# A change to a kernel

A Trainium2 kernel in raw Bass. Each change is traced through the code before it is run; then its result is given, and at the end why.

## The inputs

The reference program's inputs, by name, type and shape:

~~~text
L0_attn_a_inputs_q: float32 [8, 512, 256]
L0_attn_a_Wq: float32 [256, 256]
L0_attn_a_bq: float32 [256]
L0_attn_a_Wk: float32 [256, 256]
L0_attn_a_bk: float32 [256]
L0_attn_a_Wv: float32 [256, 256]
L0_attn_a_bv: float32 [256]
L0_attn_a_Wo: float32 [256, 256]
L0_attn_a_bo: float32 [256]
L0_attn_b_in_proj_w: float32 [1024, 256]
L0_attn_b_conv_w: float32 [512, 512, 4]
L0_attn_b_conv_b: float32 [512]
L0_attn_b_dt_w: float32 [512, 512]
L0_attn_b_dt_b: float32 [512]
L0_attn_b_A_log: float32 [512, 16]
L0_attn_b_D: float32 [512]
L0_attn_b_B_w: float32 [16, 512]
L0_attn_b_C_w: float32 [16, 512]
L0_attn_b_out_w: float32 [256, 512]
L0_ffn_Wr: float32 [256, 8]
L0_ffn_br: float32 [8]
L0_ffn_W1: float32 [8, 256, 512]
L0_ffn_b1: float32 [8, 512]
L0_ffn_W2: float32 [8, 512, 256]
L0_ffn_b2: float32 [8, 256]
~~~

## The kernel

This version passes the check below. Parts that the changes do not touch are left out, as marked.

~~~python
from contextlib import ExitStack
import concourse.bass as bass
from concourse import mybir
P = 128
BATCH, SEQ, D = 8, 512, 256
TOK = BATCH * SEQ
NCH = TOK // P
CPB = SEQ // P
KD = D // P
HEAD = 16
HPT = P // HEAD
E, HID = 8, 512
KH = HID // P
DI, NS, TAPS = 512, 16, 4
KI = DI // P
TILES = NCH + E - 1
TURNS = TILES // 2
# ... lines 18 to 23 stand in the diff
I32 = mybir.dt.int32
U32 = mybir.dt.uint32
# ... lines 26 to 28 left out
ds = bass.DynSlice
RC, RA, AHEAD = 2, 5, 3
# ... lines 31 to 64 stand in the diff
RING, WR = 4, 4
EARLY = 8
# ... lines 67 to 73 left out
Z_LAST, Y_LAST, OUT_LAST = (7, 4, 7, 4), (5, 0, 1, 7), (2, 3, 6, 4)
def h_buffers():
    free, use = [0.0] * 7, []
# ... lines 77 to 86 left out
V_TOK, V_PMAX, NV = 0, 1, 2
ROW = D + 2
# ... lines 89 to 98 left out
def build(nc, T):
    with ExitStack() as ctx:
        sems = {}
        def S(name):
            if name not in sems:
                sems[name] = ctx.enter_context(nc.semaphore(name))
            return sems[name]
# ... lines 106 to 110 left out
        mean, rstd, pmax = scales[:, :, 0], scales[:, :, 1], vals[:, :, V_PMAX]
        cst = sb("cst", [P, C_ALL])
        stats = sb("stats", [P, NCH, 6])
        nw = [sb(f"nw{i}", [P, NCH]) for i in range(4)]
# ... lines 115 to 118 left out
        tapw = sb("tapw", [P, TAPS, KD, DI])
# ... lines 120 to 124 left out
        mvec = sb("mvec", [P, 3, KI])
# ... lines 126 to 155 left out
        a_xt = s.take(KD * SEQ).rearrange("p (k t) -> p k t", k=KD)
        a_eq = s.take(KD * SEQ).rearrange("p (k t) -> p k t", k=KD)
        a_rq = s.take(KD * SEQ).rearrange("p (k t) -> p k t", k=KD)
        a_qf = s.take(KD * SEQ).rearrange("p (k t) -> p k t", k=KD)
# ... lines 160 to 165 left out
        a_ot = s.take(KD * SEQ).rearrange("p (k t) -> p k t", k=KD)
# ... lines 167 to 170 left out
        f_xt = [s.take(KD * SEQ).rearrange("p (k t) -> p k t", k=KD) for _ in range(2)]
# ... lines 172 to 196 left out
        u_raw = [s.take(KI * SEQ) for _ in range(2)]
        m_u = [u.rearrange("p (k t) -> p k t", k=KI) for u in u_raw]
        m_dt = [s.take(KI * SEQ).rearrange("p (k t) -> p k t", k=KI) for _ in range(2)]
        m_sz = s.take(KI * SEQ).rearrange("p (k t) -> p k t", k=KI)
        m_xt = [s.take(KD * (SEQ + PAD)).rearrange("p (k t) -> p k t", k=KD) for _ in range(2)]
        m_wt = [s.take(CPB * DI).rearrange("p (c d) -> p c d", c=CPB) for _ in range(2)]
        m_dbt = [s.take(CPB * DI).rearrange("p (c d) -> p c d", c=CPB) for _ in range(2)]
        m_a = [s.take(SEQ) for _ in range(RA)]
# ... lines 205 to 210 stand in the diff
        halves = [[w.rearrange("p c d -> p (c d)")[:, i * KD * SEQ:(i + 1) * KD * SEQ].rearrange("p (k t) -> p k t", k=KD)
# ... lines 212 to 217 stand in the diff
        ps = [ctx.enter_context(nc.psum_tensor(f"ps{i}", [P, 512], F32)) for i in range(8)]
        xs = [nc.dram_tensor(f"rows{r}", (TOK + 1, ROW), F32, kind="Internal").ap() for r in range(2)]
        c_rows = [nc.dram_tensor(f"c_rows{i}", (NS, SEQ), F32, kind="Internal").ap() for i in range(2)]
# ... lines 221 to 227 stand in the diff
            return 16 * (LINKS * (i // NS) + (i % NS - 2) // 2 + 1)
        def z_bank(b, o):
            return ps[(Z_LAST if b == BATCH - 1 else Z_BANK)[o]]
        def dt_bank(n, o):
            return ps[DT_BANK[o] if n else DT_FIRST[o]]
# ... lines 233 to 240 left out
        def _(sp):
# ... lines 242 to 251 left out
            sp.dma_start(mvec[:, :, :], T["mvec"]).then_inc(S("ld_m"), 16)
            def store_rows(r, b):
                at = kept(b) if r else b * CPB
                sp.dma_start(xs[r][b * SEQ:(b + 1) * SEQ, 0:D].rearrange("(c p) d -> p c d", p=P),
                             x[:, at:at + CPB, :]).then_inc(S(f"f{r}_rows"), 16)
            def scales_out(r):
                half = RING * SEQ
                sp.wait_ge(S("f_scales"), r + 1)
                for i in range(2):
                    lo = half * (i ^ r)
                    sp.dma_start(xs[r][lo:lo + half, D:ROW].rearrange("(c p) v -> p c v", p=P),
# ... lines 263 to 283 left out
            for k in range(TAPS - 1):
                send_tap(k)
            send_w1(0)
            send_tap(TAPS - 1)
            sp.wait_ge(S("f0_st0"), 16 * (TURNS + 1))
            sp.wait_ge(S("f0_st1"), 16 * TURNS)
            for b in range(BATCH):
                sp.dma_start(x[:, b * CPB:(b + 1) * CPB, :],
                             x_mid[b * SEQ:(b + 1) * SEQ].rearrange("(c p) d -> p c d", p=P))\
# ... lines 293 to 297 left out
            for b in range(BATCH):
                sp.wait_ge(S("m_cst"), 16 * (b + 1))
                for n in range(NS):
# ... lines 301 to 305 left out
                        store_c(b + 1)
# ... lines 307 to 320 stand in the diff
                    if b == BATCH - 1 and n == NS - 2:
# ... lines 322 to 327 stand in the diff
                            sp.wait_ge(S("m_y0"), KI * (BATCH - 1))
                        sp.dma_start(staged[k], xs[1][k * SEQ:(k + 1) * SEQ, 0:D].rearrange("(c p) d -> p c d", p=P))\
                            .then_inc(S(f"ld_back{k // 2}"), 16)
# ... lines 331 to 335 left out
            sp.wait_ge(S("f1_st0"), 16 * (TURNS + 1))
            sp.wait_ge(S("f1_st1"), 16 * TURNS)
        @block.gpsimd
        def _(g):
# ... lines 340 to 344 left out
            for r in range(2):
                g.dma_start(xs[r][TOK:TOK + 1], zero_row[0:1, :]).then_inc(S("row_zeroed"), 16)
            def a_bias(b):
                g.wait_ge(S("a_xn"), b + 1)
                xv = x[:, ds(CPB * b, CPB) if not isinstance(b, int) else slice(CPB * b, CPB * b + CPB), :]
                g.tensor_tensor(xv, xv, bo.unsqueeze(1).to_broadcast([P, CPB, D]), ALU.add).then_inc(S("a_bias"), 1)
# ... lines 351 to 354 left out
            def gather(r, j):
                g.indirect_dma_start(out=t_x[j % XB], out_offset=None, in_=xs[r],
                                     in_offset=bass.IndirectOffsetOnAxis(ap=idx[:, j:j + 1], axis=0))\
                    .then_inc(S(f"f_x{j % XB}"), 16)
            def send_tiles(r):
# ... lines 360 to 365 left out
                for j in range(TILES):
                    k, par = j // 2, j % 2
                    g.wait_ge(S(f"f{r}_y{par}"), k + 1)
                    g.indirect_dma_start(out=x_mid if r == 0 else T["out"].rearrange("b s d -> (b s) d"),
# ... lines 370 to 374 left out
            send_tiles(0)
# ... lines 376 to 391 stand in the diff
                g.wait_ge(S("m_scan"), KI * (i + 1))
                g.wait_ge(S(f"m_cl{i % RC}"), 16 * (i // RC + 1))
                g.tensor_tensor(h, h, m_c[i % RC].unsqueeze(1).to_broadcast([P, KI, SEQ]), ALU.mult)\
                    .then_inc(S("m_cp"), 1)
            def add_on(i):
                first = i - i % NS + i % 2
                g.wait_ge(S("m_cp"), i + 1)
                if i - 2 > first:
                    g.wait_ge(S(f"m_chain{i % 2}"), chained(i - 2))
                g.dma_start(m_h[H[first]], m_h[H[i]], accum_op=ALU.add).then_inc(S(f"m_chain{i % 2}"), 16)
            for i in range(BATCH * NS - 1):
                c_product(i)
                if i % NS in NORM_AFTER and i // NS < BATCH - 2:
                    for c in range(CPB):
                        if i % NS == NORM_AFTER[c]:
# ... lines 407 to 412 stand in the diff
            send_tiles(1)
        @block.scalar
        def _(a):
# ... lines 416 to 432 left out
            def attention(b, before, more):
# ... lines 434 to 436 left out
                for k in range(KD):
                    a.activation(a_eq[:, k, :], ps[2 + k][:, :], ACT.Exp, bias=bq[:, k:k + 1])
                    last = a.activation(a_rq[:, k, :], ps[2 + k][:, :], ACT.Relu, bias=bq[:, k:k + 1])
# ... lines 440 to 491 left out
            def tap_copy(n):
                a.wait_ge(S("tap_mm"), n + 1)
                a.activation(tapw[:, n // KD, n % KD, :], ps[n % 2][:, :], ACT.Copy).then_inc(S("tapw"), 1)
            def feed(r):
                a.wait_ge(S("f_lg"), 2 * r + 1)
                a.activation(r_ex, r_lg, ACT.Exp).then_inc(S("f_ex"), 1)
                if r == 0:
# ... lines 499 to 504 left out
                    a.activation(mvec[:, 1, :], mvec[:, 1, :], ACT.Copy, scale=0.5).then_inc(S("m_aexp"), 1)
# ... lines 506 to 511 left out
                def relu(e, par, n):
                    a.wait_ge(S(f"f{r}_ht{par}"), n + 1)
                    a.wait_ge(S(f"f{r}_ymm{par}"), n)
                    for k in range(KH):
                        last = a.activation(t_ht[par][:, k, :], ps[4 + par][:, k * P:(k + 1) * P], ACT.Relu,
                                            bias=b1t[:, row(e), k:k + 1].rearrange("p a b -> p (a b)"))
# ... lines 518 to 537 left out
            for n in range(4, KD * TAPS):
                tap_copy(n)
            def m_norm(n, c):
                if c == 0:
                    a.wait_ge(S("m_stat0"), min(n, 1) + 1)
# ... lines 543 to 566 stand in the diff
                    a.wait_ge(S("m_cst"), 16 * n)
                a.activation(m_bc[0:2 * NS, :], ps[BC_BANK][0:2 * NS, :], ACT.Copy).then_inc(S("m_bchi"), 1)
            def m_utevac(n, o):
                a.wait_ge(S("m_utr"), KI * n + o + 1)
                a.activation(m_wt[n % 2][:, :, o * P:(o + 1) * P],
                             ps[UT_BANK[o]][:, :].rearrange("p (c d) -> p c d", c=CPB), ACT.Copy)\
                    .then_inc(S("m_utc"), 1)
            def m_thevac(n, o):
                dt = dt_bank(n, o)[:, :]
                a.wait_ge(S("m_dmm"), KI * n + o + 1)
                a.activation(dt, dt, ACT.Tanh, bias=mvec[:, 1, o:o + 1], scale=0.5).then_inc(S("m_th"), 1)
# ... lines 578 to 580 left out
                    a.wait_ge(S("m_omm"), 2 * b)
                a.activation(m_sz[:, o, :], z_bank(b, o)[:, :], ACT.Tanh, scale=0.5).then_inc(S("m_zth"), 1)
# ... lines 583 to 594 stand in the diff
                b, n, k = g // SLOTS, g % SLOTS // KI, g % KI
                if n == 0:
# ... lines 597 to 601 left out
            def m_input(i, c):
                b, n = i // NS, i % NS
                if n == 0 and c == 0:
                    a.wait_ge(S("m_wt"), KI * (b + 1))
                    a.wait_ge(S("m_btc"), b + 1)
                if i >= 2:
                    a.wait_ge(S("m_tr"), KI * (i - 1))
                a.activation(m_dbt[i % 2][:, c, :], m_wt[b % 2][:, c, :], ACT.Copy, bias=1e-6,
# ... lines 610 to 616 stand in the diff
                    m_bchi(n)
                if q in TH_AT:
                    m_thevac(n, TH_AT.index(q))
                if n < BATCH - 1 and q in XTC_AT:
                    m_xtcopy(n + 1, XTC_AT.index(q))
            a.wait_ge(S("m_zero"), 2)
            a.wait_ge(S("m_stat0"), 1)
# ... lines 624 to 626 left out
            for k in range(KD):
                m_xtcopy(0, k)
# ... lines 629 to 635 stand in the diff
                m_thevac(0, o)
                if o == 2:
# ... lines 638 to 641 left out
            for c in range(XN):
# ... lines 643 to 645 left out
            for c in range(XN, CPB):
# ... lines 647 to 649 left out
            for b in range(BATCH):
                for q in range(SLOTS):
# ... lines 652 to 656 left out
                    if b and q in SKIP_AT:
                        m_skip(b - 1, SKIP_AT.index(q))
# ... lines 659 to 668 left out
                    if q in zth_at:
                        m_zevac(b, zth_at.index(q))
# ... lines 671 to 676 left out
        def _(v):
# ... lines 678 to 686 left out
            def layer_norm_scales(lo=0, hi=NCH, done=0):
                me, m2e, mo, m2o = [stats[:, lo:hi, i] for i in (1, 2, 4, 5)]
# ... lines 689 to 809 left out
            v.scalar_tensor_tensor(out=wr[:, :, :], in0=ps[0][:, 0:E].unsqueeze(1).to_broadcast([P, KD, E]), scalar=-1.0 / D,
                                   in1=wr[:, :, :], op0=ALU.mult, op1=ALU.add).then_inc(S("weights"), 1)
            a_normalise(BATCH - 1)
            a_update(BATCH - 1)
            def feed(r, updated, n_updated):
# ... lines 815 to 829 left out
                v.tensor_tensor(lg, lg, top, ALU.subtract).then_inc(S("f_lg"), 1)
                link(v.tensor_tensor(eq, eq, cst[:, C_DESC:C_DESC + E].unsqueeze(1).to_broadcast([P, NCH, E]), ALU.mult))
                link(v.tensor_reduce(r_m2, eq, AX.X, ALU.max))
                v.tensor_tensor(r_oh.rearrange("p (e c) -> p c e", e=E), eq, r_m2.unsqueeze(2).to_broadcast([P, NCH, E]), ALU.is_equal)\
# ... lines 834 to 841 left out
                link(v.tensor_tensor_scan(out=r_te, data0=ones[:, 0:E], data1=r_tl, initial=0.0,
                                          op0=ALU.mult, op1=ALU.add))
                v.tensor_scalar(r_tc, r_te, CEIL, None, ALU.add)
                link(v.scalar_tensor_tensor(out=total[:, :, 0], in0=r_te, scalar=-1.0, in1=r_tl, op0=ALU.add,
                                            op1=ALU.subtract))
                link(v.tensor_tensor_scan(out=r_cum, data0=cst[:, C_RST:C_RST + E * RUN], data1=ps[6][:, 0:E * RUN],
                                          initial=0.0, op0=ALU.mult, op1=ALU.add))
                v.wait_ge(S("by_ones"), 3 * r + 3)
                link(v.tensor_tensor(pm, rank, cum[:, :, 0:NCH], ALU.add))
                link(v.tensor_tensor(pm, pm, oh, ALU.mult))
# ... lines 852 to 854 left out
                v.scalar_tensor_tensor(out=r_pf, in0=r_hi, scalar=-CEIL, in1=r_pf, op0=ALU.add, op1=ALU.subtract)\
# ... lines 856 to 858 left out
                for i in range(NCH // GROUP):
# ... lines 860 to 862 left out
                    v.tensor_tensor(r_lo[i % 2], cst[:, C_LANE:C_LANE + P].unsqueeze(1).to_broadcast([P, GROUP, P]),
                                    r_pf[:, cs].unsqueeze(2).to_broadcast([P, GROUP, P]), ALU.is_equal)
                    link(v.tensor_tensor(r_h[i % 2], iota.unsqueeze(1).to_broadcast([P, GROUP, COLS]),
                                         r_hi[:, cs].unsqueeze(2).to_broadcast([P, GROUP, COLS]), ALU.is_equal))
                    v.tensor_tensor(r_val[i % 2], r_h[i % 2].unsqueeze(2).to_broadcast([P, GROUP, NV, COLS]),
                                    vals[:, cs, :].unsqueeze(3).to_broadcast([P, GROUP, NV, COLS]), ALU.mult)\
                        .then_inc(S("f_hot"), 1)
                c2 = r_cmp2.rearrange("p (j e) -> p j e", e=E)
                link(v.tensor_tensor(c2, iota.unsqueeze(2).to_broadcast([P, COLS, E]),
                                     r_tc.unsqueeze(1).to_broadcast([P, COLS, E]), ALU.is_ge))
# ... lines 873 to 878 left out
                def norm(k, par):
                    j = 2 * k + par
                    uses = r * ((TILES - j % XB + XB - 1) // XB) + j // XB + 1
                    v.wait_ge(S(f"f_x{j % XB}"), 16 * uses)
# ... lines 883 to 889 stand in the diff
                                     min_val=0, max_val=E - 1)
                    v.wait_ge(S(f"f{r}_ymm{par}"), k + 1)
# ... lines 892 to 901 stand in the diff
                norm(0, 0)
                norm(0, 1)
                for k in range(TURNS):
                    norm(k + 1, 0)
                    bias(k, 0)
                    if k < TURNS - 1:
                        norm(k + 1, 1)
                    result(k, 0)
                    bias(k, 1)
                    result(k, 1)
                bias(TURNS, 0)
                result(TURNS, 0)
            feed(0, "a_xupd", BATCH)
            v.wait_ge(S("ld_mid0"), 16)
            def m_stats(lo, hi):
                first_stats(lo, hi)
                v.scalar_tensor_tensor(out=nw[2][:, lo:hi], in0=mean[:, lo:hi], scalar=-1.0, in1=rstd[:, lo:hi],
                                       op0=ALU.mult, op1=ALU.mult).then_inc(S("m_stat0"), 1)
            m_stats(0, CPB)
            v.wait_ge(S("m_aexp"), 3)
            link(v.tensor_scalar(far[:, :], a_neg[:, :, :].rearrange("p k s -> p (k s)"), -2.5, None, ALU.is_lt))
# ... lines 923 to 928 stand in the diff
            def m_btcopy(n):
                v.wait_ge(S("m_btr"), n + 1)
                v.tensor_copy(m_bt[n % 2][:, :, :], ps[BT_BANK][:, :].rearrange("p (c j) -> p c j", c=CPB)[:, :, 0:NS])\
                    .then_inc(S("m_btc"), 1)
            def m_weigh(n, o):
                w = m_wt[n % 2][:, :, o * P:(o + 1) * P]
                v.wait_ge(S("m_dtr"), KI * n + o + 1)
                v.wait_ge(S("m_utc"), KI * n + o + 1)
                dt = (ps[DTT_BANK[o]] if n else dt_bank(n, o))[:, :].rearrange("p (c d) -> p c d", c=CPB)
                v.scalar_tensor_tensor(out=w, in0=dt, scalar=0.5, in1=w, op0=ALU.mult, op1=ALU.mult).then_inc(S("m_wt"), 1)
            def m_gate(b, o):
                v.wait_ge(S("m_zth"), KI * b + o + 1)
                v.scalar_tensor_tensor(out=m_sz[:, o, :], in0=m_sz[:, o, :], scalar=1.0,
                                       in1=z_bank(b, o)[:, :], op0=ALU.add, op1=ALU.mult).then_inc(S("m_sz"), 1)
            def m_add_even(b, k):
                v.wait_ge(S("m_chain0"), 16 * LINKS * (b + 1))
                v.wait_ge(S("m_y0"), KI * b + k + 1)
                y = ps[Y_BANK[k]][:, :]
                v.tensor_tensor(y, y, m_h[H[NS * b]][:, k, :], ALU.add).then_inc(S("m_add0"), 1)
            def m_add_odd(b, k):
                v.wait_ge(S("m_chain1"), 16 * LINKS * (b + 1))
                v.wait_ge(S("m_add0"), KI * b + k + 1)
                y = ps[Y_BANK[k]][:, :]
                v.tensor_tensor(y, y, m_h[H[NS * b + 1]][:, k, :], ALU.add).then_inc(S("m_add1"), 1)
            def m_final(b, k):
                v.wait_ge(S("m_add1"), KI * b + k + 1)
                v.wait_ge(S("m_sz"), KI * b + k + 1)
                v.scalar_tensor_tensor(out=m_sz[:, k, :], in0=ps[Y_BANK[k]][:, :], scalar=0.5, in1=m_sz[:, k, :],
                                       op0=ALU.mult, op1=ALU.mult).then_inc(S("m_y"), 1)
            def m_update(b, h, bank):
# ... lines 959 to 972 stand in the diff
                    m_btcopy(n)
                if q in WT_AT:
                    m_weigh(n, WT_AT.index(q))
            def m_scan(g, clip):
# ... lines 977 to 988 left out
                v.tensor_tensor_scan(out=h[:, k, :], data0=m_a[g % RA], data1=ps[SCAN_BANK[g % 3]][:, :],
                                     initial=0.0, op0=ALU.mult, op1=ALU.add).then_inc(S("m_scan"), 1)
            def m_last_product(k):
# ... lines 992 to 994 left out
                return v.tensor_tensor(h, h, c_end, ALU.mult)
# ... lines 996 to 999 left out
            def m_last_skip(k):
                v.wait_ge(S("m_ysum"), k + 1)
                v.scalar_tensor_tensor(out=ps[Y_LAST[k]][:, :], in0=m_u[(BATCH - 1) % 2][:, k, :], scalar=mvec[:, 2, k:k + 1],
                                       in1=ps[Y_LAST[k]][:, :], op0=ALU.mult, op1=ALU.add).then_inc(S("m_y0"), 1)
# ... lines 1004 to 1007 left out
            def m_last_final(k):
                v.wait_ge(S("m_add1"), KI * (BATCH - 1) + k + 1)
                v.wait_ge(S("m_sz"), KI * (BATCH - 1) + k + 1)
                v.scalar_tensor_tensor(out=m_sz[:, k, :], in0=ps[Y_LAST[k]][:, :], scalar=0.5, in1=m_sz[:, k, :],
                                       op0=ALU.mult, op1=ALU.mult).then_inc(S("m_y"), 1)
# ... lines 1013 to 1018 stand in the diff
                v.wait_ge(S("m_xupd"), 2 * (BATCH - 1) + c + 1)
                v.bn_stats(out=stats[:, place(BATCH - 1) + c, :], in_=x[:, kept(BATCH - 1) + c, :]).then_inc(S("m_stat"), 1)
            def m_close(b, q):
                for k in range(KI):
                    if q == ADD_AT[0][k]:
                        m_add_even(b, k)
                for k in range(KI):
                    if q == ADD_AT[1][k]:
                        m_add_odd(b, k)
                for k in range(KI):
                    if q == FINAL_AT[k]:
                        m_final(b, k)
            def m_all(clip):
                for b in range(BATCH):
                    for q in range(SLOTS):
# ... lines 1034 to 1038 left out
                        if b and q in UPDATE_AT:
                            m_update(b - 1, UPDATE_AT.index(q), OUT_BANK[UPDATE_AT.index(q)])
                        if b and q in STAT_AT:
                            m_stat(b - 1, STAT_AT.index(q))
                        gate_at = GATE_END if b == BATCH - 1 else GATE_AT
                        if q in gate_at:
                            m_gate(b, gate_at.index(q))
# ... lines 1046 to 1074 left out
        def _(t):
# ... lines 1076 to 1153 left out
            def x_turn(r, i):
                b = FEED_ORDER[r][i]
                if r == 0:
                    t.wait_ge(S("a_xadd"), b + 1)
# ... lines 1158 to 1165 stand in the diff
                        t.wait_ge(S("m_wt"), KI * BATCH)
                    elif i < IN_LAST:
                        t.wait_ge(S("f_raw"), BATCH + i)
                    else:
                        t.wait_ge(S("m_scan"), SLOTS * BATCH)
                for c in range(CPB):
# ... lines 1172 to 1178 stand in the diff
                t.wait_ge(S("f_xt"), BATCH * r + i + 1)
                for c in range(CPB):
# ... lines 1181 to 1202 left out
            def tap(k, d):
                t.wait_ge(S(f"ld_cw{k}"), 16 if k else 32)
                n = KD * k + d
                if n >= 2:
                    t.wait_ge(S("tapw"), n - 1)
# ... lines 1208 to 1214 left out
            def feed(r):
# ... lines 1216 to 1238 left out
                if r == 0:
# ... lines 1240 to 1246 stand in the diff
                        last = turned(ps[par][:, k * P:(k + 1) * P], t_n[par], k, 0)
# ... lines 1248 to 1251 left out
                def first(j, par, n):
# ... lines 1253 to 1273 left out
                first(0, 0, 0)
                for i in range(H):
                    even = expert(2 * i)
                    first(2 * i + 1, 1, i)
# ... lines 1278 to 1280 left out
                    first(2 * i + 2, 0, i + 1)
# ... lines 1282 to 1286 left out
            for n in range(4, KD * TAPS):
                tap(n // KD, n % KD)
            t.wait_ge(S("tapw"), TAPS * KD)
            def m_turn(n, c):
                t.wait_ge(S("m_xn"), CPB * n + c + 1)
                if n == 1 and c == 0:
                    t.wait_ge(S("m_utc"), KI)
                if n and c == 0:
                    t.wait_ge(S("m_btc"), n)
                if n >= 2 and c == 0:
                    t.wait_ge(S("m_wt"), KI * (n - 1) + 3)
# ... lines 1298 to 1316 stand in the diff
                for c in range(CPB):
                    last = t.transpose(ps[UT_BANK[o]][:, c * P:(c + 1) * P], m_u[n % 2][:, o, c * P:(c + 1) * P], ident)
                last.then_inc(S("m_utr"), 1)
# ... lines 1320 to 1328 stand in the diff
            def m_dtmm(n, o, k):
                if n == 0:
                    t.wait_ge(S("m_u"), k + 1)
                elif k == 0:
                    if o == 0:
                        t.wait_ge(S("m_u"), KI * (n + 1))
                    if o < 2:
                        t.wait_ge(S("m_utc"), KI * n + 3 + o)
                    if o >= 2:
                        t.wait_ge(S("m_wt"), KI * n + o - 1)
                mm = t.matmul(dt_bank(n, o)[:, :], dtw[:, k, o * P:(o + 1) * P], m_u[n % 2][:, k, :],
                              start=(k == 0), stop=(k == KI - 1))
                if k == KI - 1:
                    mm.then_inc(S("m_dmm"), 1)
            def m_bturn(n):
                t.wait_ge(S("m_bchi"), n + 1)
                for c in range(CPB):
                    last = t.transpose(ps[BT_BANK][:, c * P:c * P + 2 * NS], m_bc[0:2 * NS, c * P:(c + 1) * P],
                                       ident[0:2 * NS, 0:2 * NS])
                last.then_inc(S("m_btr"), 1)
            def m_dturn(n, o):
                t.wait_ge(S("m_dt1"), KI * n + o + 1)
                for c in range(CPB):
                    last = t.transpose((ps[DTT_BANK[o]] if n else dt_bank(n, o))[:, c * P:(c + 1) * P], m_dt[n % 2][:, o, c * P:(c + 1) * P], ident)
                last.then_inc(S("m_dtr"), 1)
            def m_zmm(b, o, k):
# ... lines 1355 to 1364 left out
                mm = t.matmul(z_bank(b, o)[:, :], zw[:, k, o * P:(o + 1) * P], m_xt[b % 2][:, k, PAD:],
                              start=(k == 0), stop=(k == KD - 1))
                if k == KD - 1:
                    mm.then_inc(S("m_zmm"), 1)
            def m_out(b, h, i):
                if i == 0:
                    t.wait_ge(S("m_y"), KI * (b + 1))
                    t.wait_ge(S("m_sz"), KI * (b + 1))
                c, k = 2 * h + i // KI, i % KI
                mm = t.matmul(ps[OUT_BANK[h]][:, (c % 2) * D:(c % 2) * D + D], m_sz[:, k, c * P:(c + 1) * P],
                              outw[:, k, :], start=(k == 0), stop=(k == KI - 1))
                if i == 2 * KI - 1:
                    mm.then_inc(S("m_omm"), 1)
            def m_spread(g):
# ... lines 1379 to 1384 left out
                    last = turned(ps[SCAN_BANK[g % 3]][:, c * P:(c + 1) * P], m_dbt[g // KI % 2][:, c, :], k, c)
# ... lines 1386 to 1392 stand in the diff
                        m_uturn(n, o)
                for k in range(KI):
                    if q == BC_AT[k]:
# ... lines 1396 to 1404 left out
                for c in range(CPB):
                    if n < BATCH - 1 and q == XT_AT[c]:
# ... lines 1407 to 1416 left out
            def y_sum(buffer, k, start, stop):
                mm = t.matmul(ps[Y_LAST[k]][:, :], ident, m_h[buffer][:, k, :], start=start, stop=stop)
                if stop:
                    mm.then_inc(S("m_ysum"), 1)
            first, end = NS * (BATCH - 1), NS * BATCH
            def m_sum(q):
# ... lines 1423 to 1431 left out
                for k in range(KI):
                    if q == SUM_AT[0][k]:
                        y_sum(H[first], k, True, False)
# ... lines 1435 to 1439 left out
            for c in range(CPB):
# ... lines 1441 to 1447 stand in the diff
            for o in range(2):
# ... lines 1449 to 1479 left out
            for k in range(KI):
                y_sum(H[first + 1], k, False, False)
# ... lines 1482 to 1485 left out
            for k in range(KI):
                t.wait_ge(S("m_y"), KI * (BATCH - 1) + k + 1)
                for c in range(CPB):
                    mm = t.matmul(ps[OUT_LAST[c]][:, 0:D], m_sz[:, k, c * P:(c + 1) * P], outw[:, k, :],
                                  start=(k == 0), stop=(k == KI - 1))
                    if k == KI - 1:
                        mm.then_inc(S("m_omm"), 1)
# ... lines 1493 to 1545 left out
~~~

## The check

Each version is built for the chip and then run in the instruction-level simulator with its race detector on. The run must end, and the outputs must be finite and agree with the reference within bounds. A version can fail by a data race, a semaphore race, a deadlock, NaN or inf, wrong values, a read of memory that it has not written, or a refusal by the build. The simulator fills memory that was never written with NaN and refuses most reads of bytes that still belong to an earlier tile.

## Change 1, to the kernel above

~~~diff
--- before.py
+++ after.py
@@ -18,6 +18,9 @@
 XB = 8
 XT = XB // 2
 PAD = TAPS - 1
+HALF = SEQ // 2
+TURN_OF = ((0, 0), (0, 1), (1, 1), (1, 0))
+PARTS = 3 * len(TURN_OF)
 LN_EPS, NORM_EPS = 1e-5, 1e-6
 F32 = mybir.dt.float32
 F32R = mybir.dt.float32r
@@ -31,34 +34,38 @@
 XN = 2
 SLOTS = NS * KI
 LINKS = NS // 2 - 1
-CONV_AT = ((0, 1, 2, 2, 3, 4, 5, 6), (7, 8, 8, 10, 11, 12, 13, 14), (14, 15, 16, 17, 18, 20, 21, 21), (22, 23, 24, 26, 28, 29, 30, 30))
-UT_AT = (12, 19, 25, 34)
+CONV_AT = ((0, 0, 1, 1, 2, 2, 3, 4, 4, 5, 5, 6), (7, 7, 8, 8, 9, 9, 10, 11, 11, 12, 12, 13), (14, 14, 15, 15, 16, 16, 17, 18, 18, 19, 19, 20), (21, 21, 22, 22, 23, 23, 24, 25, 25, 26, 26, 27))
+UT_AT = (11, 18, 25, 32)
 OUT_AT = ((23, 25, 25, 26, 28, 29, 32, 33), (38, 39, 41, 43, 43, 47, 49, 49))
-BC_AT = (19, 23, 27, 34)
+BC_AT = (31, 32, 32, 33)
 DT_AT = ((33, 34, 36, 36), (37, 38, 39, 40), (43, 44, 45, 47), (48, 49, 50, 51))
 DTT_AT = (40, 44, 50, 55)
 BT_AT = 41
 C_STORE = 10
+N_LOAD = 8
+JOIN_AT = (9, 16, 23, 30)
 Z_AT = ((52, 53), (54, 55), (56, 57), (58, 59))
-XT_AT = (52, 53, 55, 57)
-UC_AT = (10, 18, 25, 32)
-UTC_AT = (12, 21, 31, 36)
+XT_AT = (52, 53, 54, 56)
+UC_AT = (4, 11, 18, 25)
+UTC_AT = (13, 20, 27, 34)
 BCC_AT = 35
 TH_AT = (37, 41, 47, 52)
 ZTH_AT = (54, 56, 58, 60)
-NORM_AFTER = (9, 10, 11, 12)
-XTC_AT = (61, 63)
-ADD_AT = ((7, 8, 10, 15), (12, 14, 14, 17))
-FINAL_AT = (13, 15, 17, 21)
+NORM_AFTER = (9, 10, 11, 11)
+DIFFER_AFTER = 14
+XTC_AT = (58, 60)
+ADD_AT = ((7, 8, 14, 16), (11, 13, 15, 17))
+FINAL_AT = (12, 14, 16, 18)
 UPDATE_AT = (34, 50)
 STAT_AT = (36, 38, 58, 63)
-SKIP_AT = (3, 5, 8, 16)
+SKIP_AT = (3, 5, 13, 15)
 CLIP_AT = (38, 42, 48, 52)
 WT_AT = (40, 45, 51, 56)
 BTC_AT = 44
 GATE_AT = (55, 57, 59, 61)
-XT_BANK, CONV_BANK, UT_BANK, OUT_BANK = (0, 7), (0, 1, 0, 1), (0, 1, 0, 1), (4, 5)
-BC_BANK, BT_BANK, DT_BANK, DTT_BANK, Z_BANK, Y_BANK = 7, 7, (0, 1, 0, 1), (0, 1, 0, 1), (4, 5, 4, 5), (4, 5, 7, 4)
+XT_BANK, CONV_BANK, UT_BANK, OUT_BANK = (7, 0), (0, 1, 0, 1), (0, 1, 0, 1), (4, 5)
+BOTH_BANK = 7
+BC_BANK, BT_BANK, DT_BANK, DTT_BANK, Z_BANK, Y_BANK = 7, 7, (0, 1, 0, 1), (0, 1, 0, 1), (4, 5, 4, 5), (4, 5, 4, 5)
 SCAN_BANK = (2, 3, 6)
 DT_FIRST = (2, 3, 4, 5)
 AT_BANKS = ((6, 0, 3), (7, 3, 3), (1, 6, 2))
@@ -205,6 +212,8 @@
         m_h = [s.take(KI * SEQ).rearrange("p (k t) -> p k t", k=KI) for _ in range(5)]
         m_h += [x[:, c:c + 2 * CPB, :].rearrange("p c d -> p (c d)").rearrange("p (k t) -> p k t", k=KI)
                 for c in (RING * CPB, (RING + 2) * CPB)]
+        m_xd = x[:, CPB:2 * CPB, :].rearrange("p c d -> p (c d)").rearrange("p (s k t) -> p s k t", s=2, k=KD)
+        tap_sum = x[:, 2 * CPB:4 * CPB, :].rearrange("p c d -> p (c d)").rearrange("p (j k n) -> p j k n", j=2, k=KD)
         m_c = [s.take(SEQ) for _ in range(RC)]
         m_bc = s.take(SEQ)
         m_xn = m_bc.rearrange("p (c d) -> p c d", c=XN)
@@ -212,6 +221,7 @@
                    for i in range(2)] for w in (m_wt[0], m_dbt[0])]
         staged = [w[:, i * CPB * D:(i + 1) * CPB * D].rearrange("p (c d) -> p c d", c=CPB)
                   for w in (m_dt[0].rearrange("p k t -> p (k t)"), u_raw[0]) for i in range(2)]
+        staged += [tapw[:, k].rearrange("p d n -> p (d n)").rearrange("p (c d) -> p c d", c=CPB) for k in range(2)]
         x_turned = ([f_xt[i % 2] for i in range(BATCH)], [halves[i // IN_LAST][i % 2] for i in range(BATCH)])
         lg_raw = (r_pm, m_bc[:, 0:NCH * E])
         c_end = u_raw[0][:, 0:SEQ]
@@ -221,7 +231,13 @@
         x_mid = nc.dram_tensor("residual", (TOK, D), F32, kind="Internal").ap()
         block = ctx.enter_context(nc.Block())
         def kept(b):
-            return CPB * (b % RING)
+            return CPB if b == BATCH - 1 else 0
+        def conv_done(n, o):
+            return KI + 2 * (KI * (n - 1) + o + 1)
+        def tiles_done(r, par):
+            return r * (TURNS + 1 - par)
+        def rows_in(n):
+            return CPB if n else 0
         def place(b):
             return CPB * ((b + RING) % BATCH)
         def chained(i):
@@ -307,14 +323,28 @@
                     if n == NS - 3 and b:
                         sp.wait_ge(S("m_xupd"), 2 * b)
                         store_rows(1, b - 1)
-                    if n == 2 and 2 <= b < BATCH - 2:
-                        new = b + RING - 2
+                    if n == 2 and b >= 2:
                         sp.wait_ge(S("f1_rows"), 16 * (b - 1))
                         if b > 2:
-                            sp.wait_ge(S("ld_again"), 16 * (b - 2))
-                        sp.dma_start(x[:, kept(new):kept(new) + CPB, :],
-                                     x_mid[new * SEQ:(new + 1) * SEQ].rearrange("(c p) d -> p c d", p=P))\
-                            .then_inc(S("ld_again"), 16)
+                            sp.wait_ge(S("ld_late"), 16 * (b - 2))
+                        sp.dma_start(x[:, 0:CPB, :], x_mid[(b - 1) * SEQ:b * SEQ].rearrange("(c p) d -> p c d", p=P))\
+                            .then_inc(S("ld_late"), 16)
+                    if n == N_LOAD and b < BATCH - 2:
+                        sp.wait_ge(S("m_umm"), conv_done(b + 1, KI - 1))
+                        if b:
+                            sp.wait_ge(S("ld_rows"), 16 * b)
+                        sp.dma_start(x[:, CPB:2 * CPB, :],
+                                     x_mid[(b + 2) * SEQ:(b + 3) * SEQ].rearrange("(c p) d -> p c d", p=P))\
+                            .then_inc(S("ld_rows"), 16)
+                    if n == NS - 2 and b == BATCH - 2:
+                        sp.wait_ge(S("m_umm"), conv_done(BATCH - 1, KI - 1))
+                        sp.wait_ge(S("f1_rows"), 16 * (BATCH - 2))
+                        for k in range(RING, BATCH - 2):
+                            sp.dma_start(staged[k], xs[1][k * SEQ:(k + 1) * SEQ, 0:D].rearrange("(c p) d -> p c d", p=P))\
+                                .then_inc(S("ld_back0"), 16)
+                        sp.wait_ge(S("ld_rows"), 16 * (BATCH - 2))
+                        sp.dma_start(x[:, CPB:2 * CPB, :], x_mid[(BATCH - 1) * SEQ:BATCH * SEQ].rearrange("(c p) d -> p c d", p=P))\
+                            .then_inc(S("ld_rows"), 16)
                     if b == BATCH - 1 and n == NS - 4:
                         sp.wait_ge(S("f_tr"), BATCH + FEED_ORDER[1].index(2) + 1)
                         sp.dma_start(c_end, c_rows[b % 2][NS - 1].partition_broadcast(P)).then_inc(S("m_c_end"), 16)
@@ -322,6 +352,8 @@
                         break
                     if b == BATCH - 1 and n in BACK_AT:
                         k = BACK_AT.index(n)
+                        if k == 0:
+                            sp.wait_ge(S("ld_back0"), 32)
                         sp.wait_ge(S("f1_rows"), 16 * RING)
                         sp.wait_ge(S("m_exp"), SLOTS * (BATCH - 1))
                         if k >= 2:
@@ -376,16 +408,26 @@
             g.wait_ge(S("m_stat0"), 1)
             for xt in m_xt:
                 g.memset(xt[:, :, 0:PAD], 0.0).then_inc(S("m_zero"), 1)
+            g.wait_ge(S("m_stat0"), 2)
+            g.wait_ge(S("tapw"), TAPS * KD)
+            for j in range(2):
+                g.tensor_tensor(tap_sum[:, j], tapw[:, TAPS - 1 - 2 * j], tapw[:, TAPS - 2 - 2 * j], ALU.add)\
+                    .then_inc(S("m_zero"), 1)
+            def m_differ(n):
+                g.wait_ge(S("m_xtc"), KD * (n + 1))
+                for s in range(2):
+                    g.tensor_tensor(m_xd[:, s], m_xt[n % 2][:, :, PAD + 1 - 2 * s:PAD + SEQ - 2 * s:2],
+                                    m_xt[n % 2][:, :, PAD:PAD + SEQ - 1:2], ALU.subtract).then_inc(S("m_xd"), 1)
+            m_differ(1)
             def m_norm(n, c):
                 if c == 0:
                     g.wait_ge(S("m_cst"), 16 * n)
                     g.wait_ge(S("m_btr"), n)
-                    if n >= RING:
-                        g.wait_ge(S("ld_again"), 16 * (n - RING + 1))
+                    g.wait_ge(S("ld_rows"), 16 * (n - 1))
                 if c >= XN:
                     g.wait_ge(S("m_xct"), CPB * n + c - XN + 1)
                 i = CPB * n + c
-                g.tensor_scalar(m_xn[:, c % XN, :], x[:, kept(n) + c, :], rstd[:, i:i + 1], nw[2][:, i:i + 1],
+                g.tensor_scalar(m_xn[:, c % XN, :], x[:, rows_in(n) + c, :], rstd[:, i:i + 1], nw[2][:, i:i + 1],
                                 ALU.mult, ALU.add).then_inc(S("m_xn"), 1)
             def c_product(i):
                 h = m_h[H[i]]
@@ -407,6 +449,8 @@
                             m_norm(i // NS + 2, c)
                 if i % NS >= 2 and i < BATCH * NS - 4:
                     add_on(i)
+                if i % NS == DIFFER_AFTER and i // NS < BATCH - 2:
+                    m_differ(i // NS + 2)
             for lo, at in ((0, RING * CPB), (RING * CPB, 0)):
                 g.tensor_copy(vals[:, lo:lo + RING * CPB, V_TOK], cst[:, C_TOK + at:C_TOK + at + RING * CPB])\
                     .then_inc(S("tok"), 1)
@@ -543,24 +587,26 @@
                     if n:
                         a.wait_ge(S("m_cst"), 16 * n)
                         a.wait_ge(S("m_btr"), n)
-                    if n >= RING:
-                        a.wait_ge(S("ld_again"), 16 * (n - RING + 1))
                 if c >= XN:
                     a.wait_ge(S("m_xct"), CPB * n + c - XN + 1)
                 i = CPB * n + c
-                a.activation(m_xn[:, c % XN, :], x[:, kept(n) + c, :], ACT.Identity, bias=nw[2][:, i:i + 1],
+                a.activation(m_xn[:, c % XN, :], x[:, rows_in(n) + c, :], ACT.Identity, bias=nw[2][:, i:i + 1],
                              scale=rstd[:, i:i + 1]).then_inc(S("m_xn"), 1)
             def m_xtcopy(n, k):
                 a.wait_ge(S("m_xct"), CPB * (n + 1))
                 if n >= 2 and k == 0:
                     a.wait_ge(S("m_zmm"), KI * (n - 1))
                 a.activation(m_xt[n % 2][:, k, PAD:], ps[XT_BANK[k]][:, :], ACT.Copy).then_inc(S("m_xtc"), 1)
-            def m_uevac(n, o):
-                a.wait_ge(S("m_umm"), KI * n + o + 1)
+            def m_uevac(o):
+                a.wait_ge(S("m_umm"), o + 1)
+                a.activation(m_u[0][:, o, :], ps[CONV_BANK[o]][:, :], ACT.Identity, bias=mvec[:, 0, o:o + 1])\
+                    .then_inc(S("m_u"), 1)
+            def m_both(n, o):
+                a.wait_ge(S("m_umm"), conv_done(n, o) - 1)
                 if n >= 2:
                     a.wait_ge(S("m_y0"), KI * (n - 2) + o + 1)
-                a.activation(m_u[n % 2][:, o, :], ps[CONV_BANK[o]][:, :], ACT.Identity, bias=mvec[:, 0, o:o + 1])\
-                    .then_inc(S("m_u"), 1)
+                a.activation(m_u[n % 2][:, o, 1::2], ps[BOTH_BANK][:, o % 2 * HALF:(o % 2 + 1) * HALF], ACT.Identity,
+                             bias=mvec[:, 0, o:o + 1]).then_inc(S("m_both"), 1)
             def m_bchi(n):
                 a.wait_ge(S("m_bcmm"), n + 1)
                 if n:
@@ -583,12 +629,8 @@
             def m_skip(b, k):
                 if k < 2:
                     a.wait_ge(S("m_sz"), KI * (b + 1))
-                if k == 2:
-                    a.wait_ge(S("m_xtc"), KD * min(b + 3, BATCH))
-                    if b == 0:
-                        a.wait_ge(S("m_btc"), 2)
-                if k == 3:
-                    a.wait_ge(S("m_y"), KI * b + 1)
+                else:
+                    a.wait_ge(S("m_y"), KI * b + k - 1)
                 a.activation(ps[Y_BANK[k]][:, :], m_u[b % 2][:, k, :], ACT.Copy, scale=mvec[:, 2, k:k + 1])\
                     .then_inc(S("m_y0"), 1)
             def m_decay(g):
@@ -610,7 +652,7 @@
                              scale=m_bt[b % 2][:, c, n:n + 1]).then_inc(S("m_dbt"), 1)
             def m_pre(n, q):
                 if q in UC_AT:
-                    m_uevac(n, UC_AT.index(q))
+                    m_both(n, UC_AT.index(q))
                 if q in UTC_AT:
                     m_utevac(n, UTC_AT.index(q))
                 if q == BCC_AT:
@@ -629,7 +671,7 @@
             for o in range(KI):
                 if o:
                     m_utevac(0, o - 1)
-                m_uevac(0, o)
+                m_uevac(o)
             m_utevac(0, KI - 1)
             m_bchi(0)
             for o in range(KI):
@@ -883,7 +925,7 @@
                     if k:
                         v.wait_ge(S(f"f{r}_tr{par}"), k)
                     v.tensor_scalar(t_n[par], t_x[j % XB][:, 0:D], t_x[j % XB][:, D:D + 1], t_x[j % XB][:, D + 1:ROW],
-                                    ALU.subtract, ALU.mult).then_inc(S(f"f{r}_n{par}"), 1)
+                                    ALU.subtract, ALU.mult).then_inc(S(f"f_n{par}"), 1)
                 def bias(k, par):
                     j = 2 * k + par
                     e = v.value_load(tile_e[0:1, ds(j, 1)] if not isinstance(j, int) else tile_e[0:1, j:j + 1],
@@ -892,10 +934,10 @@
                     if not (isinstance(k, int) and k == 0):
                         v.wait_ge(S(f"f{r}_st{par}"), 16 * k)
                     v.tensor_tensor(t_y[par], ps[6 + par][:, 0:D], b2[:, row(e), :].rearrange("p a d -> p (a d)"), ALU.add)\
-                        .then_inc(S(f"f{r}_yb{par}"), 1)
+                        .then_inc(S(f"f_yb{par}"), 1)
                 def result(k, par):
                     j = 2 * k + par
-                    v.wait_ge(S(f"f{r}_yb{par}"), k + 1)
+                    v.wait_ge(S(f"f_yb{par}"), tiles_done(r, par) + k + 1)
                     v.scalar_tensor_tensor(out=t_y[par], in0=t_y[par], scalar=tabs[:, j:j + 1],
                                            in1=t_x[j % XB][:, 0:D], op0=ALU.mult, op1=ALU.add).then_inc(S(f"f{r}_y{par}"), 1)
                 v.wait_ge(S(f"ld_ffn{r}"), LD_FFN)
@@ -923,6 +965,12 @@
             v.tensor_reduce(far_sum[:, :], far[:, :], AX.X, ALU.add).then_inc(S("weights"), 1)
             v.wait_ge(S("by_ones"), 4)
             link(v.tensor_copy(far_flag[:, :], ps[6][:, 0:1]))
+            def m_join(n, o):
+                v.wait_ge(S("m_both"), KI * (n - 1) + o + 1)
+                v.wait_ge(S("m_umm"), conv_done(n, o))
+                u = m_u[n % 2][:, o, :].rearrange("p (t s) -> p t s", s=2)
+                v.tensor_tensor(u, ps[CONV_BANK[o]][:, :].rearrange("p (s t) -> p t s", s=2),
+                                u[:, :, 1].unsqueeze(2).to_broadcast([P, HALF, 2]), ALU.add).then_inc(S("m_u"), 1)
             def m_clip(n, o):
                 v.wait_ge(S("m_th"), KI * n + o + 1)
                 v.tensor_scalar(m_dt[n % 2][:, o, :], dt_bank(n, o)[:, :], 1.0, 2e-4, ALU.add, ALU.max).then_inc(S("m_dt1"), 1)
@@ -959,14 +1007,16 @@
                 v.wait_ge(S("m_omm"), 2 * b + h + 1)
                 c = kept(b) + 2 * h
                 xv = x[:, c:c + 2, :]
-                if b >= RING:
-                    v.wait_ge(S("ld_again"), 16 * (b - RING + 1))
+                if b:
+                    v.wait_ge(S("ld_late"), 16 * b)
                 v.tensor_tensor(xv, ps[bank][:, :].rearrange("p (c d) -> p c d", c=2), xv, ALU.add)\
                     .then_inc(S("m_xupd"), 1)
             def m_stat(b, c):
                 v.wait_ge(S("m_xupd"), 2 * b + c // 2 + 1)
                 v.bn_stats(out=stats[:, place(b) + c, :], in_=x[:, kept(b) + c, :]).then_inc(S("m_stat"), 1)
             def m_pre(n, q):
+                if n and q in JOIN_AT:
+                    m_join(n, JOIN_AT.index(q))
                 if q in CLIP_AT:
                     m_clip(n, CLIP_AT.index(q))
                 if q == BTC_AT:
@@ -1013,6 +1063,7 @@
             def m_last_update(c):
                 done = 2 * (BATCH - 1) + c + 1
                 v.wait_ge(S("m_omm"), done)
+                v.wait_ge(S("ld_rows"), 16 * (BATCH - 1))
                 xv = x[:, kept(BATCH - 1) + c, :]
                 v.tensor_tensor(xv, ps[OUT_LAST[c]][:, 0:D], xv, ALU.add).then_inc(S("m_xupd"), 1)
             def m_last_stat(c):
@@ -1158,8 +1209,8 @@
                     if i >= 3:
                         t.wait_ge(S("f_raw"), i - 2)
                 else:
-                    if b < RING:
-                        t.wait_ge(S(f"ld_back{b // 2}"), 32)
+                    if b < BATCH - 2:
+                        t.wait_ge(S(f"ld_back{b // 2 % 2}"), 64 if b < 2 else 32)
                     else:
                         t.wait_ge(S("m_xupd"), 2 * b + 1 if b == BATCH - 1 else 2 * (b + 1))
                     if i == 0:
@@ -1172,7 +1223,7 @@
                     if r and b == BATCH - 1 and c:
                         t.wait_ge(S("m_xupd"), 2 * b + c + 1)
                     for k in range(KD):
-                        rows = staged[b][:, c, :] if r and b < RING else x[:, (kept(b) if r else CPB * b) + c, :]
+                        rows = staged[b][:, c, :] if r and b < BATCH - 2 else x[:, (kept(b) if r else CPB * b) + c, :]
                         last = turned(ps[FEED_PAIR[r][i][k]][:, c * P:(c + 1) * P], rows, k, c)
                 last.then_inc(S("f_tr"), 1)
             def logits(r, i):
@@ -1240,7 +1291,7 @@
                     tap(1, 1)
                     t.wait_ge(S("tapw"), KD * 2)
                 def tr(par, n):
-                    t.wait_ge(S(f"f{r}_n{par}"), n + 1)
+                    t.wait_ge(S(f"f_n{par}"), tiles_done(r, par) + n + 1)
                     if not (isinstance(n, int) and n == 0):
                         t.wait_ge(S(f"f{r}_xt{par}"), n)
                     for k in range(KD):
@@ -1298,19 +1349,40 @@
                 for k in range(KD):
                     last = turned(ps[XT_BANK[k]][:, c * P:(c + 1) * P], m_xn[:, c % XN, :], k, c)
                 last.then_inc(S("m_xct"), 1)
+            def m_conv_first(o, i):
+                if o == 0 and i == 0:
+                    t.wait_ge(S("m_xtc"), KD)
+                if o >= 2 and i == 0:
+                    t.wait_ge(S("m_utc"), o - 1)
+                d, k = i // TAPS, i % TAPS
+                mm = t.matmul(ps[CONV_BANK[o]][:, :], tapw[:, k, d, o * P:(o + 1) * P], m_xt[0][:, d, k:k + SEQ],
+                              start=(i == 0), stop=(i == TAPS * KD - 1))
+                if i == TAPS * KD - 1:
+                    mm.then_inc(S("m_umm"), 1)
             def m_conv(n, o, i):
+                part, (d, j) = i // len(TURN_OF), TURN_OF[i % len(TURN_OF)]
+                first, last = i % len(TURN_OF) == 0, (i + 1) % len(TURN_OF) == 0
                 if o == 0 and i == 0:
+                    t.wait_ge(S("m_zero"), 4)
                     t.wait_ge(S("m_xtc"), KD * n + 1)
-                if o == 0 and i == TAPS:
+                if o == 0 and i == 2:
                     t.wait_ge(S("m_xtc"), KD * n + 2)
+                if o == 0 and part and first:
+                    t.wait_ge(S("m_xd"), 2 * (n - 1) + part)
                 if o == 1 and i == 0 and n >= 2:
                     t.wait_ge(S("m_wt"), KI * n)
                 if o >= 2 and i == 0:
                     t.wait_ge(S("m_utc"), KI * n + o - 1)
-                d, k = i // TAPS, i % TAPS
-                mm = t.matmul(ps[CONV_BANK[o]][:, :], tapw[:, k, d, o * P:(o + 1) * P], m_xt[n % 2][:, d, k:k + SEQ],
-                              start=(i == 0), stop=(i == TAPS * KD - 1))
-                if i == TAPS * KD - 1:
+                if part == 0:
+                    out, lo = ps[BOTH_BANK], o % 2 * HALF
+                    w = tap_sum[:, j, d, o * P:(o + 1) * P]
+                    mm = t.matmul(out[:, lo:lo + HALF], w, m_xt[n % 2][:, d, PAD - 2 * j:PAD - 2 * j + SEQ - 1:2],
+                                  start=first, stop=last)
+                else:
+                    out, lo = ps[CONV_BANK[o]], (2 - part) * HALF
+                    w = tapw[:, TAPS - part - 2 * j, d, o * P:(o + 1) * P]
+                    mm = t.matmul(out[:, lo + j:lo + HALF], w, m_xd[:, part - 1, d, 0:HALF - j], start=first, stop=last)
+                if i == PARTS - 1 or i == len(TURN_OF) - 1:
                     mm.then_inc(S("m_umm"), 1)
             def m_uturn(n, o):
                 t.wait_ge(S("m_u"), KI * n + o + 1)
@@ -1320,9 +1392,7 @@
             def m_bcmm(n, k):
                 if k == 0:
                     t.wait_ge(S("m_xtc"), KD * (n + 1))
-                if k == 0 and n >= 2:
-                    t.wait_ge(S("m_y"), KI * (n - 2) + 3)
-                t.wait_ge(S("m_u"), KI * n + k + 1)
+                t.wait_ge(S("m_u"), KI * (n + 1) if n else k + 1)
                 mm = t.matmul(ps[BC_BANK][0:2 * NS, :], bcw[:, k, :], m_u[n % 2][:, k, :], start=(k == 0), stop=(k == KI - 1))
                 if k == KI - 1:
                     mm.then_inc(S("m_bcmm"), 1)
@@ -1386,7 +1456,7 @@
                 last.then_inc(S("m_tr"), 1)
             def m_prep(n, q):
                 for o in range(KI):
-                    for i in range(TAPS * KD):
+                    for i in range(PARTS):
                         if q == CONV_AT[o][i]:
                             m_conv(n, o, i)
                     if q == UT_AT[o]:
@@ -1441,7 +1511,7 @@
                 m_turn(0, c)
             for o in range(KI):
                 for i in range(TAPS * KD):
-                    m_conv(0, o, i)
+                    m_conv_first(o, i)
                     if o and i == TAPS:
                         m_uturn(0, o - 1)
                         m_bcmm(0, o - 1)
~~~

### Trace

1. Hunks in order.
- Constants: `HALF`=256, `TURN_OF`, `PARTS`=12; slots retimed; `XT_BANK`=(7,0), `BOTH_BANK`=7, `Y_BANK`=(4,5,4,5).
- `m_xd` views x chunks 4..7, `tap_sum` chunks 8..15; `staged[4:6]` view `tapw[:,0]` and `tapw[:,1]`.
- `kept`, `conv_done`, `tiles_done`, `rows_in`.
- SP: `ld_again` replaced by `ld_late` (chunks 0..3) and `ld_rows` (chunks 4..7); staged loads on `ld_back0`.
- GpSimd: `tap_sum`, `m_differ`, `m_norm` via `rows_in`.
- ScalarE: `m_uevac(o)`, `m_both`, `m_skip` waits.
- VectorE: `f_n`, `f_yb` shared over r; `m_join`; `ld_late` and `ld_rows` waits.
- TensorE: `ld_back` waits, `m_conv_first`, three-part `m_conv`, `m_bcmm` waits.

2. Arithmetic. u[t]=Σ w_k·xt[t+k], with xt index 3+t holding x[t]. Part 0, j=0: (w3+w2)·x[2m]; j=1: (w1+w0)·x[2m-2]. Part 1: s=0 holds x[2m+1]-x[2m]; w3·d0[m]+w1·d0[m-1] goes to lo=256, the odd half. The sum is w3x[2m+1]+w2x[2m]+w1x[2m-1]+w0x[2m-2]=u[2m+1]. Part 2: s=1 holds x[2m-1]-x[2m]; w2·d1[m]+w0·d1[m-1] gives w3x[2m]+w2x[2m-1]+w1x[2m-2]+w0x[2m-3]=u[2m]. At m=0 the j=1 term is zero and `lo + j` skips it. Slices 4:515:2, 2:513:2, 3:514:2 and 1:512:2 each give 256 elements inside 515. The formula agrees.

3. PSUM flags. `TURN_OF` starts with j=0, so `start` covers the whole half. In `CONV_BANK[o]` part 1 ends before part 2 starts. The Trainium skill, "PSUM — Partial Sum Buffer", says the first-matmul flag clears bits and leaves data, so the odd half survives.

4. `m_umm`: batch 0 gives 4, later (n,o) give 2 each. `conv_done(1,0)`=6, so part 0 is 5, matching `conv_done(n, o) - 1`. `conv_done(7,3)`=60=4+2·28. `m_both` count for (1,0) is 1 and for (7,3) is 28, matching `m_join`.

5. `f_n`, `f_yb`: TURNS=19. Round 0 gives 20 norms for par 0 and 19 for par 1; `tiles_done(1,0)`=20, `tiles_done(1,1)`=19. Consistent.

6. `ld_rows`: b=0..5 give 96, the last load gives 112, which `m_last_update` waits for. `ld_late`: b=2..7 load rows of batch b-1; `m_update(b)` for b=1..6 waits 16·b. `ld_back0`: two loads give 32, `k == 0` waits 32, then 64 for b<2; b=4,5 wait 32. Each wait sits at a point with nothing else in flight on that semaphore.

7. Chunks 4..7 as batch-1 rows, then `m_xd`. `m_differ(1)` waits `m_xtc`≥4, after `m_xct`≥8, so after all `m_norm(1,·)` reads. VectorE statistics of those chunks: GpSimd has already waited `m_stat0`≥2. That the second increment covers chunks 4..15 is suggested by `min(n, 1) + 1`; the call is left out. The same wait guards the `tap_sum` overwrite.

8. Chunks 4..7 in steady state. The load for batch b+2 waits `conv_done(b+1,3)`, the last `m_xd` reader. `m_norm(n)` waits 16·(n-1): n=2 gives 16, n=7 gives 96. `m_differ(n)` waits `m_xtc`≥2(n+1), which follows the norms through `m_xct`. The final load waits `conv_done(7,3)`. Each reuse is closed by a wait.

9. `m_differ` reading the pad: s=1 reads index 2, zeroed by the GpSimd memset. GpSimd itself never waits `m_zero`. The Trainium skill, "GPSIMD Engine Reference", warns about partitions written by a different core; here the partitions are the same. Also `a.wait_ge(S("m_zero"), 2)` precedes ScalarE's `m_xtcopy`, and `m_differ` waits `m_xtc`, so the order is carried transitively. Waiting for 2 on `m_zero` while increments 3 and 4 follow from the same engine counts in queue order.

10. `staged[4:6]` over `tapw[0:2]`: readers are `m_conv` up to (7,3), covered by the wait for 60. `tap_sum` readers of `tapw` finish before `m_zero`≥4, which TensorE waited for. Stores: `f1_rows`≥96 covers batches 0..5. Batch 5 is stored at b=6, n=13, before n=14 on the same queue, so no deadlock arises.

11. Bank 7, part 0 of (n,0) at slot 0 against `m_xtcopy(n,0)`: `m_xtc`≥2n+1 and `XT_BANK[0]`=7. Closed. Bank 0 is first written in part 1, after `m_xtc`≥2n+2. Closed.

12. Bank 7, part 0 of (n,o) against ScalarE's `m_both(n,o-1)` read. Are they ordered, the halves being disjoint columns of one bank?
- o=2: waits `m_utc`≥4n+1, `m_utevac(n,0)` at slot 13. On ScalarE `m_both(n,1)` is at slot 11, earlier in the queue. Closed.
- o=3: waits `m_utc`≥4n+2 at slot 20, after `m_both(n,2)` at 18. Closed.
- o=1: at slots 7,7,8,8, the only wait is `m_wt`≥4n for n≥2, from the previous batch. `m_both(n,0)` is at ScalarE slot 4; `m_join(n,0)` at 9 and `m_uturn(n,0)` at 11 come later. No wait in `m_conv` names `m_both`.

13. An indirect order for o=1 runs through `m_spread`. `m_input(i, c)` on ScalarE produces `m_dbt`, which `m_spread(g)` consumes; its waits are left out. ScalarE slot 4 is state 1; `m_input` for state 2 waits `m_tr`≥4 and is consumed by spread g=8. TensorE also waits on scans (three scan banks), which wait on `m_decay`. Scan g needs decay g, issued by ScalarE up to `RA` ahead, so the chain depends on the slot layout. For n=1 the placement of `m_prep(1, q)` is also left out. The printed lines neither close nor prove this race; the gap of three slots matches the pattern of the old timing.

14. `m_bcmm(n,0)` on bank 7 waits `m_u`≥4(n+1), after `m_join(n,3)`, after `m_both(n,3)`. The dropped `m_y` wait served `Y_BANK[2]`=7, now gone. `m_turn` into bank 7 waits `m_btc`≥n. Closed.

15. `m_join` reads the CONV bank; `m_uturn` overwrites it after `m_u`. `m_join` takes one PSUM and one SBUF input, and its broadcast input overlaps the output: per t, s=0 is written first, then s=1 reads the unchanged odd value. `m_u[n%2]` earlier readers: `m_y0` wait is kept in `m_both`, and `m_join` follows it. `c_end` and `staged` alias `u_raw[0]` only at the end.

16. `m_skip(b,2)` waits `m_y`≥4b+1 (final 0, slot 12, bank 4); k=3 waits 4b+2 (slot 14, bank 5). Slots 13 and 15 follow; `m_add_even` at 14 and 16, finals at 16 and 18. `m_both(n,0)` at slot 4 waits `m_y0`≥4(n-2)+1, from `m_skip` at slot 3 on the same queue; o=1: slot 11 after 5; o=2: 18 after 13; o=3: 25 after 15. No cycle. `m_out` waits `m_y`≥4(b+1).

17. Chunks 0..3: `ld_late` waits `f1_rows`≥16(b-1), the store of batch b-2. Does it wait for `m_stat(b-2,c)`, which reads those chunks at slots 36..63 of iteration b-1? The store waited only `m_xupd`. The load comes at n=2 of b; the old `ld_again` had identical waits over chunks that `m_stat(b-2)` also read, and the `m_c` ring waits at lines 301 to 305, tied to `m_cp` and so to scans of batch b, are left out. Scan 0 of batch b follows slot 63 on VectorE, which makes closure likely with RC=2.

18. Weighing. Counts, arithmetic and buffer reuse close on printed lines. No certain fault is found. The riskiest new access is part 0 of (n,1) in bank 7 beside `m_both(n,0)`, whose order rests on the ScalarE-to-`m_spread` chain; its siblings are closed by `t.wait_ge(S("m_utc"), KI * n + o - 1)`. A pass is forecast, with a bank-7 race as the main alternative.

Verdict before the run: it passes the check (chance of passing: 62 in 100).

### Result

The version failed with a data race.

~~~text
PsumBankConflict: PSUM bank conflict (core 0): PE WRITE(ps7) and the earlier Activation READ(ps7) both use PSUM bank 7, partitions 0-31, and nothing orders them: the earlier instruction is Activation instruction #356 and engine PE is only synchronized with Activation instructions through #353.
Prior Instruction I-3552 : ACT Activation wait:S[m_umm]>=5 out=[dt.float32@arena_set+2049:[[34850, 128], [2, 256]]] in=[dt.float32@ps7_set:[[512, 128], [1, 256]], dt.float32@mvec_set:[[12, 128], [1, 1]], 1, 0] func=ActivationFunctionType.Identity  update:S[m_both]++1
Current Instruction I-18149 :  PE Matmult out=[dt.float32@ps7_set+256:[[512, 128], [1, 256]]] in=[dt.float32@arena_set+11273:[[34850, 128], [2, 256]], dt.float32@x_set+2176:[[8192, 128], [1, 128]]] start_tensor_calc=True stop_tensor_calc=False tile_size=(128, 128) tile_position=(0, 0) 
~~~

## Trying a fix

Steps 12 and 13 found it. Instruction #356, waiting `m_umm`>=5 and updating `m_both`, is `m_both(1,0)`; the write at `ps7_set+256` with `x_set+2176` is `m_conv(1,1,0)`. TensorE knew ScalarE only through #353. The repair is a wait there on `m_both`, for every n.

~~~diff
--- before.py
+++ after.py
@@ -1370,4 +1370,6 @@
                 if o == 0 and part and first:
                     t.wait_ge(S("m_xd"), 2 * (n - 1) + part)
+                if o == 1 and i == 0:
+                    t.wait_ge(S("m_both"), KI * (n - 1) + 1)
                 if o == 1 and i == 0 and n >= 2:
                     t.wait_ge(S("m_wt"), KI * n)
~~~

`m_both(n,0)` is increment 4(n-1)+1 of a semaphore that only ScalarE raises, in order, so the read of bank 7 ends before the write. ScalarE reaches it at slot 4 and TensorE waits at slot 7; its own need, `m_umm`, comes from the earlier output, so a deadlock is unlikely. Outputs 2 and 3 are closed by `m_utc`. A later fault could still have been hidden, above all the reuse of chunks 0 to 3 in step 17. Chance of passing: 82 in 100.

The patched version passed the check.

The run confirms the `m_both` wait: it orders ScalarE's read of bank 7 before the write for output 1, at every n from 1, and no second fault showed; the patched version was not run on a chip. This cures the fault. The loops that place the slots are partly left out, so the absence of a deadlock rests on the run and not on the printed lines. Outputs 2 and 3 keep their `m_utc` waits, and the printed code shows no other place to mend.

## Why change 1 failed

The rule comes from the Trainium skill, "PSUM — Partial Sum Buffer": accesses of two engines must be ordered per bank and quadrant, even on disjoint columns. Before the change, outputs 0 and 1 used banks 0 and 1 of `CONV_BANK`, and the reuse at `o >= 2` waited on `m_utc`.

On a chip, if the two overlap in time, that page gives a collision error and wrong data for the reader (not run).

The trace in hindsight. Step 12 found the pair: "No wait in `m_conv` names `m_both`." Step 13 then looked for an indirect order through `m_spread`, admitted "The printed lines neither close nor prove this race", and leaned on "the gap of three slots matches the pattern of the old timing". Slot numbers set issue order within one engine and order nothing between engines. The old timing was no evidence either, because the bank sharing between outputs 0 and 1 is new.

Step 18 forecast a pass on that unproven chain and cited a closing line only for the siblings. Its sentence "Counts, arithmetic and buffer reuse close on printed lines" also claims too much, since steps 7 and 17 rest part of the buffer reuse on lines left out. The printed code showed the gap: `o >= 2` has a wait on a ScalarE semaphore, while for output 1 the `m_wt` wait sits under `n >= 2` and counts the previous batch.

Step 17 also leaned on the old code's waits and on lines left out, and called closure only likely. The patched version keeps those lines, and the check raised nothing there. The counts in steps 4 to 6 hold on recount. The last sentence of step 6 is not shown for `ld_back0`: the printed lines do not rule out that the loads into `staged[0]` and `staged[1]` are in flight at TensorE's wait for 32. That wait is safe because SP itself waits for 32 before it issues those loads.

To carry over. When a change lets two engines use one PSUM bank in the same quadrant, even on disjoint columns, find for every index, the first reuse included, what orders the two accesses: a wait, or a chain of waits and queue order. A few slots of distance in the schedule is not such an order.
